# A change to a kernel

A Trainium2 kernel in raw Bass. Each change is traced through the code before it is run; then its result is given, and at the end why.

## The inputs

From the reference program:

~~~python
kernel_name = 'mk_conv_preact_d2_conv_nchw256_r4_9e6244'
_drawn_inputs = setup_inputs
def setup_inputs(seed: int=0):
    np.random.seed(seed)
    _w = jnp.asarray
    def _rec_inputs():
        import jax
        import jax.numpy as jnp
        _gk = jax.random.key(seed)
        x = -0.000125 + 0.9999 * jax.random.normal(jax.random.fold_in(_gk, 1), (2, 64, 64, 64), jnp.float32)
        return x
    x = _rec_inputs()
    def _L0_conv_setup():
        import jax, jax.numpy as jnp
        import numpy as np
        B, N, D = (2, 64, 64)
        key = jax.random.key(seed)
        ks = jax.random.split(key, 9)
        s = 1.0 / np.sqrt(D)
        return {'pair_repr': jax.random.normal(ks[0], (B, N, N, D), dtype=jnp.float32), 'Wa': jax.random.uniform(ks[1], (D, D), jnp.float32, -s, s), 'ba': jax.random.uniform(ks[2], (D,), jnp.float32, -s, s), 'Wb': jax.random.uniform(ks[3], (D, D), jnp.float32, -s, s), 'bb': jax.random.uniform(ks[4], (D,), jnp.float32, -s, s), 'Wg': jax.random.uniform(ks[5], (D, D), jnp.float32, -s, s), 'bg': jax.random.uniform(ks[6], (D,), jnp.float32, -s, s), 'Wo': jax.random.uniform(ks[7], (D, D), jnp.float32, -s, s), 'bo': jax.random.uniform(ks[8], (D,), jnp.float32, -s, s)}
    _L0_conv_all = _L0_conv_setup()
    _L0_conv_in = {k: v for k, v in _L0_conv_all.items() if k in ('Wa', 'ba', 'Wb', 'bb', 'Wg', 'bg', 'Wo', 'bo')}
    del _L0_conv_all
    def _L1_conv_setup():
        import jax, jax.numpy as jnp
        import numpy as np
        from jax import lax
        B, C, H, W = (8, 64, 32, 32)
        KS = 4
        key = jax.random.key(seed)
        x = jax.random.normal(key, (B, C, H, W), dtype=jnp.float32)
        k1 = jnp.array([1.0, 3.0, 3.0, 1.0], dtype=jnp.float32)
        k2 = jnp.outer(k1, k1)
        k2 = k2 / k2.sum() * 4.0
        filt = jnp.broadcast_to(k2[None, None, :, :], (C, 1, KS, KS)).astype(jnp.float32)
        return {'x': x, 'filt': filt}
    _L1_conv_all = _L1_conv_setup()
    _L1_conv_in = {k: v for k, v in _L1_conv_all.items() if k in ('filt',)}
    del _L1_conv_all
    return {'x': x, 'L0_conv_Wa': _L0_conv_in['Wa'], 'L0_conv_ba': _L0_conv_in['ba'], 'L0_conv_Wb': _L0_conv_in['Wb'], 'L0_conv_bb': _L0_conv_in['bb'], 'L0_conv_Wg': _L0_conv_in['Wg'], 'L0_conv_bg': _L0_conv_in['bg'], 'L0_conv_Wo': _L0_conv_in['Wo'], 'L0_conv_bo': _L0_conv_in['bo'], 'L1_conv_filt': _L1_conv_in['filt']}
def setup_inputs(seed=0):
    import zlib
    import numpy as np
    out = dict(_drawn_inputs(seed))
    spreads = {}
    factors = {}
    for name, (base, spread) in spreads.items():
        noise = np.random.default_rng([zlib.crc32(name.encode()), seed]).standard_normal(out[name].shape)
        drawn = base * np.exp(spread * noise) if base else spread * noise
        out[name] = jnp.asarray(drawn.astype(out[name].dtype))
    for name, factor in factors.items():
        out[name] = (out[name] * factor).astype(out[name].dtype)
    return out
~~~

## The kernel

This version passes the check below. Lines that stand in the diff are not repeated here, as marked.

~~~python
import numpy as np
# ... lines 2 to 47 stand in the diff
            return ctx.enter_context(nc.sbuf_tensor(name, shape, fp32))
        def pb(name, shape):
            return ctx.enter_context(nc.psum_tensor(name, shape, fp32))
# ... lines 51 to 109 stand in the diff
        a_done, abd_ready = sem("a_done"), sem("abd_ready")
        b_done, bsb_ready = sem("b_done"), sem("bsb_ready")
# ... lines 112 to 125 stand in the diff
            load_slab(0)
            sp.dma_start(par[:, 0:MASKS], params[:, 0:MASKS]).then_inc(masks_in, 16)
            load_nat(0)
            load_nat(1)
            sp.dma_start(par[:, MASKS:], params[:, MASKS:]).then_inc(params_in, 16)
            for w in range(1, WAVES):
# ... lines 132 to 180 stand in the diff
            normalise(1, range(GP, 2 * GP))
            inverse_root(1, 0, XJOBS[1])
            pool.wait_ge(params_in, 16)
            for g in range(GROUPS):
# ... lines 185 to 197 stand in the diff
        def _(act):
            act.wait_ge(half_set, 1)
            nc.scalar.activation(warm[:], half[:, 0:1], ACT.Sigmoid)
            act.wait_ge(scal_ready, 1)
# ... lines 202 to 208 stand in the diff
                nc.scalar.activation(rt[:, g, :], ps_t[:], ACT.Copy).then_inc(rt_ready, 1)
            def a_out(g):
                act.wait_ge(a_done, g + 1)
                if g >= 2:
                    act.wait_ge(ab_done, g - 1)
                src = ps_a[:].rearrange("p (c t j) -> p c t j", c=CH, t=2)
                for p2 in range(2):
                    for i2 in range(2):
                        last = nc.scalar.activation(
                            abd[64 * i2:64 * i2 + 64, g % 2, :, p2, i2, :],
                            src[64 * p2:64 * p2 + 64, :, i2, :], ACT.Identity,
                            bias=bcol[64 * p2:64 * p2 + 64, 0:1])
# ... lines 221 to 247 stand in the diff
            def link(ins):
                steps[0] += 1
                ins.then_inc(dve_step, 1)
                dve.wait_ge(dve_step, steps[0])
            products = [0]
# ... lines 253 to 402 stand in the diff
                    pe.wait_ge(norm_act, 1)
                pe.wait_ge(norm_pool, g + 1)
                if g >= 1:
                    pe.wait_ge(rt_ready, g)
                for c in range(CH):
                    p = g * GP + 2 * c
                    last = nc.tensor.transpose(ps_t[:, c * 128:(c + 1) * 128],
                                               xn[:, p:p + 2, :].rearrange("p n d -> p (n d)"), ident)
                last.then_inc(t_done, 1)
            def product_a(g):
                pe.wait_ge(rt_ready, g + 1)
                if g >= 1:
                    pe.wait_ge(abd_ready, g)
                nc.tensor.matmul(ps_a[:], W_A, rt[:, g, :], start=True, stop=True).then_inc(a_done, 1)
            def product_b(g):
                if g >= 1:
                    pe.wait_ge(bsb_ready, g)
                for c in range(CH):
                    last = nc.tensor.matmul(ps_b[:, c * 128:(c + 1) * 128], rt[:, g, c * 128:(c + 1) * 128], W_B,
                                            start=True, stop=True)
                last.then_inc(b_done, 1)
            def product_g(g):
                if g >= 1:
                    pe.wait_ge(gate_ready, g)
                nc.tensor.matmul(ps_g[:], W_G, rt[:, g, :], start=True, stop=True).then_inc(g_done, 1)
            def product_ab(g):
                pe.wait_ge(abd_ready, g + 1)
                pe.wait_ge(bsb_ready, g + 1)
                if g >= 1:
                    pe.wait_ge(zt_ready, g)
                for c in range(CH):
# ... lines 434 to 498 stand in the diff
            for n, a in arrays.items()]
    out = nc.dram_tensor("out", arrays["x"].shape, mybir.dt.float32, kind="ExternalOutput").ap()
    preact_pair_mix_blur(nc, *args, out)
    return _run(nc, [arrays], core_ids=[0]).results[0]["out"]
~~~

## The check

Each version is built for the chip and then run in the instruction-level simulator with its race detector on. The run must end, and the outputs must be finite and agree with the reference within bounds. A version can fail by a data race, a semaphore race, a deadlock, NaN or inf, wrong values, a read of memory that it has not written, or a refusal by the build. The simulator fills memory that was never written with NaN and refuses most reads of bytes that still belong to an earlier tile.

## Change 1, to the kernel above

~~~diff
--- before.py
+++ after.py
@@ -2,46 +2,45 @@
 import concourse.bass as bass
 from concourse import mybir
 from contextlib import ExitStack
-def shape_constants():
+BLOCKS = 8
+ROWS = 8
+CHUNKS = 8
+TAPS = 16
+def mask_columns():
     p = np.arange(128)
-    pair = (p % 32) // 2
-    ident = np.eye(128, dtype=np.float32)
-    average = (pair[:, None] == pair[None, :]).astype(np.float32) / 8
-    eighths = np.full((128, 128), 0.125, np.float32)
-    select = (pair[:, None] == np.arange(16)[None, :]).astype(np.float32)
-    return [average, eighths, select, ident]
-def parameter_rows(Wa, ba, Wb, bb, Wg, bg, Wo, bo, filt):
+    chunk = p // 16
+    average = (chunk[:, None] == chunk[None, :]) / 16.0
+    spread = np.full((128, 128), 1 / 16.0)
+    select = chunk[:, None] == np.arange(CHUNKS)[None, :]
+    last = p % BLOCKS == BLOCKS - 1
+    above = (p[:, None] == p[None, :] + 1) & ~last[None, :]
+    return [m.astype(np.float32) for m in (average, spread, select, np.eye(128), above, last[:, None])]
+def parameter_columns(Wa, ba, Wb, bb, Wg, bg, Wo, bo, filt):
     weights = np.zeros((128, 4, 128), np.float32)
     for n, m in enumerate((Wa, Wg, Wb, Wo)):
         weights[:64, n, :64] = m
         weights[64:, n, 64:] = m
     cols = np.tile(np.stack([ba, bg], axis=1), (2, 1))
     rows = np.tile(np.concatenate([bb, bo])[None, :], (128, 1))
-    taps = np.asarray(filt).reshape(2, 32, 16).transpose(1, 0, 2).reshape(32, 32)
-    return [weights.reshape(128, 512), cols, rows, np.tile(taps, (4, 1))]
+    taps = filt.reshape(2, CHUNKS, 2, 2, TAPS).transpose(1, 3, 0, 2, 4).reshape(16, 4 * TAPS)
+    return [weights.reshape(128, 512), cols, rows, np.repeat(taps, BLOCKS, axis=0)]
 def preact_pair_mix_blur(nc, x, params, out):
     fp32 = mybir.dt.float32
     ALU = mybir.AluOpType
     ACT = mybir.ActivationFunctionType
     B, C, H, D = x.shape
+    WP = 2 * CHUNKS
     PAIRS = B * C // 2
-    WAVES = 4
-    WP = PAIRS // WAVES
-    GP = 8
-    CH = GP // 2
+    WAVES = PAIRS // WP
+    CH = CHUNKS // 2
+    GP = 2 * CH
     GROUPS = PAIRS // GP
-    Q = 128 // (2 * WP)
-    ROWS = H // Q
-    SLABS = 2 * WP
     EPS = 1e-5
     x_nat = x.rearrange("b (g t) j d -> (t j) (b g) d", t=2)
-    mid = nc.dram_tensor("x1_scratch", (B, C, H, D), fp32, kind="Internal").ap()
-    mid_nat = mid.rearrange("b (g t) j d -> (t j) (b g) d", t=2)
-    def wave_of(t, w):
+    def slab_view(t, w, p2):
         b, h = divmod(w, WAVES // B)
-        return t[b, h * SLABS:(h + 1) * SLABS, :, :]
-    def slab_view(t, w):
-        return wave_of(t, w).rearrange("s (q r) d -> q s (r d)", q=Q)
+        return t[b, h * 2 * WP:(h + 1) * 2 * WP, :, :].rearrange(
+            "(c p t) (q r) d -> p c (t q) (r d)", p=2, t=2, q=BLOCKS)[p2]
     ctx = ExitStack()
     with ctx:
         def sb(name, shape):
@@ -51,59 +50,55 @@
         def sem(name):
             return ctx.enter_context(nc.semaphore(name))
         par = sb("par", [128, params.shape[1]])
-        ends = np.cumsum([0, 128, 128, WP, 128, 4 * 128, 2, 2 * D, 2 * 16]).tolist()
-        average, eighths, select, ident, wbd, bcol, brow, ftap = (
+        ends = np.cumsum([0, 128, 128, CHUNKS, 128, 128, 1, 4 * 128, 2, 2 * D, 4 * TAPS]).tolist()
+        average, spread, select, ident, above, last_block, wbd, bcol, brow, ftap = (
             par[:, a:b] for a, b in zip(ends, ends[1:]))
-        MASKS = ends[4]
+        MASKS = ends[6]
         W_A, W_G, W_B, W_O = (wbd[:, 128 * n:128 * n + 128] for n in range(4))
-        brow = brow.rearrange("p (n d) -> p n d", n=2)
-        ftap = ftap.rearrange("p (h k) -> p h k", h=2)
-        fsum = sb("fsum", [128, 2, 2])
-        xslab = sb("xslab", [128, WAVES, ROWS * D])
+        bb = brow[:, 0:D].rearrange("p (n d) -> p n d", n=1)
+        bo = brow[:, D:2 * D].rearrange("p (n d) -> p n d", n=1)
+        ftap = ftap.rearrange("p (n a b) -> p n a b", a=4, b=4)
+        own_taps = sb("own_taps", [128, 2, 2, 6])
+        xs = sb("xs", [128, WAVES, 2, ROWS, D])
         xnat = sb("xnat", [128, PAIRS, D])
         xn = sb("xn", [128, PAIRS, D])
-        xb = sb("xb", [128, PAIRS, D])
+        xb = sb("xb", [128, WAVES, 2, ROWS, D])
         rt = sb("rt", [128, GROUPS, CH * 128])
         abd = sb("abd", [128, 2, CH, 2, 2, 64])
-        bsb = sb("bsb", [128, GROUPS, CH, 128])
-        gate = sb("gate", [128, GROUPS, CH * 128])
-        zt = sb("zt", [128, GROUPS, CH * 128])
-        x1 = sb("x1", [128, PAIRS, D])
-        x1s = sb("x1s", [128, 2, ROWS + 1, D])
-        y = sb("y", [128, 2, ROWS, D])
-        stats = sb("stats", [128, 2, WAVES, 2, 6])
-        mv = sb("mv", [128, 2, WAVES, 2])
-        mean = sb("mean", [128, 2, WAVES])
-        dev = sb("dev", [128, 2, WAVES])
-        spread = sb("spread", [128, 2, WAVES])
-        veps = sb("veps", [128, 2, WAVES])
-        rstd = sb("rstd", [128, 2, WAVES])
-        nmr = sb("nmr", [128, 2, WAVES])
+        bsb = sb("bsb", [128, 2, CH, 128])
+        gate = sb("gate", [128, 2, CH * 128])
+        zt = sb("zt", [128, WAVES, ROWS, 128])
+        x1 = sb("x1", [128, WAVES, 2, ROWS + 1, D])
+        y = sb("y", [128, WAVES, 2, ROWS, D])
+        part = sb("part", [128, 2, WAVES, 2, 6])
+        mv = sb("mv", [128, 2, WAVES, 2, 2])
+        mean = sb("mean", [128, 2, WAVES, 2])
+        dev = sb("dev", [128, 2, WAVES, 2])
+        second = sb("second", [128, 2, WAVES, 2])
+        veps = sb("veps", [128, 2, WAVES, 2])
+        norm = sb("norm", [128, 2, WAVES, 2, 2])
+        sel = sb("sel", [128, WAVES * 4, CHUNKS])
+        scal = sb("scal", [128, WAVES, 2, 2, CHUNKS])
+        coef = sb("coef", [128, WAVES, 2, 6])
+        pad = sb("pad", [128, WAVES, 2])
+        half = sb("half", [128, 2 * WAVES])
         warm = sb("warm", [128, 1])
-        sel = sb("sel", [128, WAVES, 2, WP])
-        scal = sb("scal", [128, WAVES, 2, WP])
-        coef = sb("coef", [128, 2, 6])
-        half = sb("half", [128, WAVES])
         ps_t = pb("ps_t", [128, 512])
         ps_a = pb("ps_a", [128, 512])
         ps_b = pb("ps_b", [128, 512])
         ps_g = pb("ps_g", [128, 512])
         ps_ab = pb("ps_ab", [128, 512])
-        ps_o = pb("ps_o", [128, 512])
+        ps_o = pb("ps_o", [128, 1024])
         ps_s = pb("ps_s", [128, 512])
+        ps_stat, ps_row = ps_s[:, 0:128], ps_s[:, 128:256]
         masks_in, params_in = sem("masks_in"), sem("params_in")
-        slab_in = [sem(f"slab_in{w}") for w in range(WAVES)]
+        xs_in = [sem(f"xs_in{w}") for w in range(WAVES)]
         nat_in = [sem(f"nat_in{g}") for g in range(GROUPS)]
-        mid_out = [sem(f"mid_out{w}") for w in range(WAVES)]
-        mid_in = [sem(f"mid_in{w}") for w in range(WAVES)]
-        stored = [sem(f"stored{w}") for w in range(WAVES)]
-        half_set = sem("half_set")
-        abd_zeroed = sem("abd_zeroed")
+        stored = sem("stored")
+        half_set, abd_zeroed = sem("half_set"), sem("abd_zeroed")
         dve_step = sem("dve_step")
-        to_stat = sem("to_stat")
-        stat_done = sem("stat_done")
-        veps_done, rstd_done = sem("veps_done"), sem("rstd_done")
-        scal_ready = sem("scal_ready")
+        to_stat, stat_done = sem("to_stat"), sem("stat_done")
+        veps_done, rstd_done, scal_ready = sem("veps_done"), sem("rstd_done"), sem("scal_ready")
         norm_pool, norm_dve, norm_act = sem("norm_pool"), sem("norm_dve"), sem("norm_act")
         xb_ready = sem("xb_ready")
         t_done, rt_ready = sem("t_done"), sem("rt_ready")
@@ -112,14 +107,20 @@
         g_done, gate_ready = sem("g_done"), sem("gate_ready")
         ab_done, zt_ready = sem("ab_done"), sem("zt_ready")
         o_done, x1_ready = sem("o_done"), sem("x1_ready")
+        row_done, row_ready = sem("row_done"), sem("row_ready")
         coef_ready, base_ready, y_ready = sem("coef_ready"), sem("base_ready"), sem("y_ready")
         block = ctx.enter_context(nc.Block())
         XJOBS = [range(0, 1), range(1, 2), range(2, WAVES)]
         POOL0, DVE0, ACT0 = range(0, 3), range(3, 6), range(6, 8)
+        def scalar_of(p, k):
+            w, n = divmod(p, WP)
+            return scal[:, w, k, n % 2, n // 2:n // 2 + 1]
         @block.sync
         def _(sp):
             def load_slab(w):
-                sp.dma_start(xslab[:, w, :], slab_view(x, w)).then_inc(slab_in[w], 16)
+                for p2 in range(2):
+                    sp.dma_start(xs[:, w, p2, :, :].rearrange("p r d -> p (r d)"),
+                                 slab_view(x, w, p2)).then_inc(xs_in[w], 16)
             def load_nat(g):
                 sp.dma_start(xnat[:, g * GP:(g + 1) * GP, :],
                              x_nat[:, g * GP:(g + 1) * GP, :]).then_inc(nat_in[g], 16)
@@ -132,49 +133,31 @@
                 load_slab(w)
                 load_nat(2 * w)
                 load_nat(2 * w + 1)
-            def store(w):
-                sp.wait_ge(y_ready, w + 1)
-                sp.dma_start(slab_view(out, w),
-                             y[:, w % 2, :, :].rearrange("p r d -> p (r d)")).then_inc(stored[w], 16)
             for w in range(WAVES):
-                for n in range(2):
-                    g = 2 * w + n
-                    sp.wait_ge(x1_ready, g + 1)
-                    sp.dma_start(mid_nat[:, g * GP:(g + 1) * GP, :],
-                                 x1[:, g * GP:(g + 1) * GP, :]).then_inc(mid_out[w], 16)
-                    if n == 0 and w >= 2:
-                        store(w - 2)
-                sp.wait_ge(mid_out[w], 32)
-                if w >= 2:
-                    sp.wait_ge(y_ready, w - 1)
-                rows = wave_of(mid, w)
-                for q in range(Q):
-                    n = ROWS + 1 if q < Q - 1 else ROWS
-                    sp.dma_start(x1s[q * SLABS:(q + 1) * SLABS, w % 2, 0:n, :],
-                                 rows[:, q * ROWS:q * ROWS + n, :]).then_inc(mid_in[w], 16)
-            for w in range(WAVES - 2, WAVES):
-                store(w)
-            for w in range(WAVES):
-                sp.wait_ge(stored[w], 16)
+                for p2 in range(2):
+                    sp.wait_ge(y_ready, 2 * w + p2 + 1)
+                    sp.dma_start(slab_view(out, w, p2),
+                                 y[:, w, p2, :, :].rearrange("p r d -> p (r d)")).then_inc(stored, 16)
+            sp.wait_ge(stored, 16 * 2 * WAVES)
         @block.gpsimd
         def _(pool):
             nc.gpsimd.memset(half[:], -0.5).then_inc(half_set, 1)
             pool.wait_ge(half_set, 1)
             def inverse_root(job, k, ws):
                 pool.wait_ge(veps_done, job + 1)
-                nc.gpsimd.tensor_tensor(rstd[:, k, ws.start:ws.stop], veps[:, k, ws.start:ws.stop],
-                                        half[:, 0:len(ws)], ALU.pow).then_inc(rstd_done, 1)
+                v = veps[:, k, ws.start:ws.stop, :].rearrange("p w n -> p (w n)")
+                nc.gpsimd.tensor_tensor(norm[:, k, ws.start:ws.stop, 0, :], v.rearrange("p (w n) -> p w n", n=2),
+                                        half[:, 0:2 * len(ws)].rearrange("p (w n) -> p w n", n=2),
+                                        ALU.pow).then_inc(rstd_done, 1)
             def normalise(g, pairs):
                 pool.wait_ge(nat_in[g], 16)
                 for p in pairs:
-                    w, n = divmod(p, WP)
-                    last = nc.gpsimd.tensor_scalar(xn[:, p, :], xnat[:, p, :], scal[:, w, 0, n:n + 1],
-                                                   scal[:, w, 1, n:n + 1], ALU.mult, ALU.add)
+                    last = nc.gpsimd.tensor_scalar(xn[:, p, :], xnat[:, p, :], scalar_of(p, 0), scalar_of(p, 1),
+                                                   ALU.mult, ALU.add)
                 last.then_inc(norm_pool, 1)
-            def add_bo(g):
-                nc.gpsimd.tensor_tensor(
-                    xb[:, g * GP:(g + 1) * GP, :], xnat[:, g * GP:(g + 1) * GP, :],
-                    brow[:, 1:2, :].broadcast_to([128, GP, D]), ALU.add).then_inc(xb_ready, 1)
+            def add_bo(w, p2):
+                nc.gpsimd.tensor_tensor(xb[:, w, p2, :, :], xs[:, w, p2, :, :],
+                                        bo.broadcast_to([128, ROWS, D]), ALU.add).then_inc(xb_ready, 1)
             inverse_root(0, 0, XJOBS[0])
             pool.wait_ge(scal_ready, 1)
             normalise(0, POOL0)
@@ -185,13 +168,12 @@
                 if g + 2 < GROUPS:
                     pool.wait_ge(scal_ready, min((g + 2) // 2 + 1, 3))
                     normalise(g + 2, range((g + 2) * GP, (g + 3) * GP))
-                add_bo(g)
+                pool.wait_ge(xs_in[g // 2], 32)
+                add_bo(g // 2, g % 2)
                 if g == 0:
                     inverse_root(2, 0, XJOBS[2])
-                if g == 4:
-                    inverse_root(3, 1, range(0, 1))
-                if g == 6:
-                    inverse_root(4, 1, range(1, 2))
+                if g in (3, 5):
+                    inverse_root(3 + (g - 3) // 2, 1, range((g - 3) // 2, (g - 3) // 2 + 1))
             for w in range(2, WAVES):
                 inverse_root(3 + w, 1, range(w, w + 1))
         @block.scalar
@@ -202,7 +184,7 @@
             act.wait_ge(nat_in[0], 16)
             for p in ACT0:
                 last = nc.scalar.activation(xn[:, p, :], xnat[:, p, :], ACT.Identity,
-                                            bias=scal[:, 0, 1, p:p + 1], scale=scal[:, 0, 0, p:p + 1])
+                                            bias=scalar_of(p, 1), scale=scalar_of(p, 0))
             last.then_inc(norm_act, 1)
             def transposed_out(g):
                 act.wait_ge(t_done, g + 1)
@@ -221,27 +203,37 @@
                 last.then_inc(abd_ready, 1)
             def gate_out(g):
                 act.wait_ge(g_done, g + 1)
-                nc.scalar.activation(gate[:, g, :], ps_g[:], ACT.Sigmoid,
+                if g >= 2:
+                    act.wait_ge(zt_ready, g - 1)
+                nc.scalar.activation(gate[:, g % 2, :], ps_g[:], ACT.Sigmoid,
                                      bias=bcol[:, 1:2]).then_inc(gate_ready, 1)
+            def row_out(w):
+                act.wait_ge(row_done, w + 1)
+                act.wait_ge(to_stat, 3 * 3 + 2 * w + 2)
+                for p2 in range(2):
+                    nc.scalar.activation(x1[:, w, p2, ROWS, :], ps_row[:, p2 * D:(p2 + 1) * D], ACT.Identity,
+                                         bias=pad[:, w, p2:p2 + 1]).then_inc(row_ready, 1)
             def filter_base(w):
                 act.wait_ge(coef_ready, w + 1)
-                if w >= 2:
-                    act.wait_ge(stored[w - 2], 16)
-                nc.scalar.activation(y[:, w % 2, :, :], x1s[:, w % 2, 0:ROWS, :], ACT.Identity,
-                                     bias=coef[:, w % 2, 4:5], scale=coef[:, w % 2, 0:1]).then_inc(base_ready, 1)
+                for p2 in range(2):
+                    nc.scalar.activation(y[:, w, p2, :, :], x1[:, w, p2, 0:ROWS, :], ACT.Identity,
+                                         bias=coef[:, w, p2, 4:5], scale=coef[:, w, p2, 0:1]).then_inc(base_ready, 1)
             act.wait_ge(params_in, 16)
             act.wait_ge(abd_zeroed, 1)
             transposed_out(0)
             for g in range(GROUPS + 1):
-                if g >= 5 and g % 2 == 1:
-                    filter_base((g - 5) // 2)
                 if g < GROUPS:
                     a_out(g)
+                    if g >= 4 and g % 2 == 0:
+                        filter_base((g - 4) // 2)
                     gate_out(g)
                 if g + 1 < GROUPS:
                     transposed_out(g + 1)
-            for w in range(WAVES - 2, WAVES):
-                filter_base(w)
+                if g >= 3 and g % 2 == 1:
+                    row_out((g - 3) // 2)
+            filter_base(WAVES - 2)
+            row_out(WAVES - 1)
+            filter_base(WAVES - 1)
         @block.vector
         def _(dve):
             steps = [0]
@@ -253,150 +245,200 @@
             def product_done():
                 products[0] += 1
                 dve.wait_ge(stat_done, products[0])
-            def partition_stats(k, w, src):
-                for n in range(2):
-                    last = nc.vector.bn_stats(stats[:, k, w, n, :], src[:, n * 512:(n + 1) * 512])
+            def partition_stats(k, ws, src):
+                for w in ws:
+                    for p2 in range(2):
+                        last = nc.vector.bn_stats(part[:, k, w, p2, :], src(w, p2).rearrange("p r d -> p (r d)"))
                 link(last)
-                return nc.vector.bn_aggr(mv[:, k, w, :], stats[:, k, w, :, :].rearrange("p a b -> p (a b)"))
+                for w in ws:
+                    for p2 in range(2):
+                        last = nc.vector.bn_aggr(mv[:, k, w, p2, :], part[:, k, w, p2, :])
+                last.then_inc(to_stat, 1)
             def group_stats(k, ws):
                 s = slice(ws.start, ws.stop)
-                n = len(ws)
+                n = 2 * len(ws)
+                ps = ps_stat[:, 0:n].rearrange("p (w n) -> p w n", n=2)
                 product_done()
-                link(nc.vector.tensor_copy(mean[:, k, s], ps_s[:, 0:n]))
-                link(nc.vector.tensor_tensor(dev[:, k, s], mv[:, k, s, 0], mean[:, k, s], ALU.subtract))
-                link(nc.vector.tensor_tensor(dev[:, k, s], dev[:, k, s], dev[:, k, s], ALU.mult))
-                nc.vector.tensor_tensor(spread[:, k, s], dev[:, k, s], mv[:, k, s, 1], ALU.add).then_inc(to_stat, 1)
+                link(nc.vector.tensor_copy(mean[:, k, s, :], ps))
+                link(nc.vector.tensor_tensor(dev[:, k, s, :], mv[:, k, s, :, 0], mean[:, k, s, :], ALU.subtract))
+                link(nc.vector.tensor_tensor(dev[:, k, s, :], dev[:, k, s, :], dev[:, k, s, :], ALU.mult))
+                if k == 1:
+                    nc.vector.tensor_scalar(pad[:, ws.start, :], mean[:, 1, ws.start, :], last_block, None, ALU.mult)
+                nc.vector.tensor_tensor(second[:, k, s, :], dev[:, k, s, :], mv[:, k, s, :, 1],
+                                        ALU.add).then_inc(to_stat, 1)
+            def group_variance(k, ws):
+                s = slice(ws.start, ws.stop)
                 product_done()
-                nc.vector.tensor_scalar_add(veps[:, k, s], ps_s[:, 0:n], EPS).then_inc(veps_done, 1)
+                nc.vector.tensor_scalar_add(veps[:, k, s, :],
+                                            ps_stat[:, 0:2 * len(ws)].rearrange("p (w n) -> p w n", n=2),
+                                            EPS).then_inc(veps_done, 1)
             def minus_mean_rstd(job, k, ws):
                 s = slice(ws.start, ws.stop)
                 dve.wait_ge(rstd_done, job + 1)
-                link(nc.vector.scalar_tensor_tensor(nmr[:, k, s], mean[:, k, s], -1.0, rstd[:, k, s],
+                link(nc.vector.scalar_tensor_tensor(norm[:, k, s, 1, :], mean[:, k, s, :], -1.0, norm[:, k, s, 0, :],
                                                     ALU.mult, ALU.mult))
-            def select_pairs(ws):
+            def x_stats(ws):
                 for w in ws:
-                    nc.vector.tensor_scalar(sel[:, w, 0, :], select, rstd[:, 0, w:w + 1], None, ALU.mult)
-                    last = nc.vector.tensor_scalar(sel[:, w, 1, :], select, nmr[:, 0, w:w + 1], None, ALU.mult)
-                last.then_inc(to_stat, 1)
+                    dve.wait_ge(xs_in[w], 32)
+                partition_stats(0, ws, lambda w, p2: xs[:, w, p2, :, :])
+            def x_scalars(job):
+                ws = XJOBS[job]
+                minus_mean_rstd(job, 0, ws)
+                n = 4 * len(ws)
+                dve.wait_ge(masks_in, 16)
+                nc.vector.tensor_tensor(
+                    sel[:, 0:n, :],
+                    norm[:, 0, ws.start:ws.stop, :, :].rearrange("p w k (n o) -> p (w k n) o", o=1)
+                    .broadcast_to([128, n, CHUNKS]),
+                    select.rearrange("p (o c) -> p o c", o=1).broadcast_to([128, n, CHUNKS]),
+                    ALU.mult).then_inc(to_stat, 1)
             def scalars_out(ws):
                 product_done()
-                n = len(ws) * 2 * WP
-                nc.vector.tensor_copy(scal[:, ws.start:ws.stop, :, :].rearrange("p w k n -> p (w k n)"),
-                                      ps_s[:, 0:n]).then_inc(scal_ready, 1)
+                n = len(ws) * 4 * CHUNKS
+                nc.vector.tensor_copy(scal[:, ws.start:ws.stop, :, :, :].rearrange("p w k n c -> p (w k n c)"),
+                                      ps_stat[:, 0:n]).then_inc(scal_ready, 1)
             def b_out(g):
                 dve.wait_ge(b_done, g + 1)
+                if g >= 2:
+                    dve.wait_ge(ab_done, g - 1)
                 nc.vector.tensor_tensor(
-                    bsb[:, g, :, :].rearrange("p c (t l) -> p (c t) l", t=2),
+                    bsb[:, g % 2, :, :].rearrange("p c (t l) -> p (c t) l", t=2),
                     ps_b[:].rearrange("p (n l) -> p n l", l=D),
-                    brow[:, 0:1, :].broadcast_to([128, GP, D]), ALU.add).then_inc(bsb_ready, 1)
+                    bb.broadcast_to([128, GP, D]), ALU.add).then_inc(bsb_ready, 1)
             def z_out(g):
                 dve.wait_ge(gate_ready, g + 1)
                 dve.wait_ge(ab_done, g + 1)
-                nc.vector.tensor_tensor(zt[:, g, :], ps_ab[:], gate[:, g, :], ALU.mult).then_inc(zt_ready, 1)
-            def x1_out(g):
-                dve.wait_ge(o_done, g + 1)
-                dve.wait_ge(xb_ready, g + 1)
                 nc.vector.tensor_tensor(
-                    x1[:, g * GP:(g + 1) * GP, :], ps_o[:].rearrange("p (n e) -> p n e", e=D),
-                    xb[:, g * GP:(g + 1) * GP, :], ALU.add).then_inc(x1_ready, 1)
+                    zt[:, g // 2, :, 64 * (g % 2):64 * (g % 2 + 1)].rearrange("p r n -> p n r"),
+                    ps_ab[:].rearrange("p (n r) -> p n r", r=ROWS),
+                    gate[:, g % 2, :].rearrange("p (n r) -> p n r", r=ROWS), ALU.mult).then_inc(zt_ready, 1)
+            def x1_out(w, n):
+                dve.wait_ge(o_done, 2 * w + n + 1)
+                if n == 0:
+                    dve.wait_ge(xb_ready, 2 * w + 2)
+                rows = slice(n * ROWS // 2, (n + 1) * ROWS // 2)
+                nc.vector.tensor_tensor(
+                    x1[:, w, :, rows, :].rearrange("p n r d -> p r n d"),
+                    ps_o[:, 512 * n:512 * n + 512].rearrange("p (r n d) -> p r n d", n=2, d=D),
+                    xb[:, w, :, rows, :].rearrange("p n r d -> p r n d"), ALU.add).then_inc(x1_ready, 1)
             def filter_stats(w):
-                dve.wait_ge(mid_in[w], 16 * Q)
-                partition_stats(1, w, x1s[:, w % 2, 0:ROWS, :].rearrange("p r d -> p (r d)")).then_inc(to_stat, 1)
+                dve.wait_ge(x1_ready, 2 * w + 2)
+                partition_stats(1, range(w, w + 1), lambda w, p2: x1[:, w, p2, 0:ROWS, :])
             def filter_coefs(w):
-                h, r = w % 2, w % 2
                 minus_mean_rstd(3 + w, 1, range(w, w + 1))
-                nc.vector.tensor_copy(x1s[(Q - 1) * SLABS:128, r, ROWS, :],
-                                      mean[(Q - 1) * SLABS:128, 1, w:w + 1].broadcast_to([SLABS, D]))
-                nc.vector.tensor_scalar(coef[:, r, 4:6], fsum[:, h, :], nmr[:, 1, w:w + 1], None, ALU.mult)
-                taps = ftap[:, h, :].rearrange("p (a b) -> p a b", a=4)[:, 1:4:2, 1:4:2]
-                link(nc.vector.tensor_scalar(coef[:, r, 0:4].rearrange("p (a b) -> p a b", a=2), taps,
-                                             rstd[:, 1, w:w + 1], None, ALU.mult))
-                nc.vector.tensor_scalar_add(coef[:, r, 0:1], coef[:, r, 0:1], 1.0).then_inc(coef_ready, 1)
-            def filter_tap(w, n):
-                r = w % 2
-                whole, left, edge = y[:, r, :, :], y[:, r, :, 0:D - 1], y[:, r, :, D - 1:D]
-                here, below = x1s[:, r, 0:ROWS, :], x1s[:, r, 1:ROWS + 1, :]
+                h = w % 2
+                for k, cols in ((1, slice(4, 6)), (0, slice(0, 4))):
+                    n = cols.stop - cols.start
+                    last = nc.vector.tensor_tensor(
+                        coef[:, w, :, cols], own_taps[:, h, :, cols],
+                        norm[:, 1, w, k, :].rearrange("p (n o) -> p n o", o=1).broadcast_to([128, 2, n]), ALU.mult)
+                link(last)
+                nc.vector.tensor_scalar_add(coef[:, w, :, 0:1], coef[:, w, :, 0:1], 1.0).then_inc(coef_ready, 1)
+            def filter_tap(w, p2, n):
+                yw, c = y[:, w, p2, :, :], coef[:, w, p2, :]
+                left, edge = yw[:, :, 0:D - 1], yw[:, :, D - 1:D]
+                here, below = x1[:, w, p2, 0:ROWS, :], x1[:, w, p2, 1:ROWS + 1, :]
                 if n == 0:
-                    dve.wait_ge(base_ready, w + 1)
-                    link(nc.vector.scalar_tensor_tensor(left, here[:, :, 1:D], coef[:, r, 1:2], left,
-                                                        ALU.mult, ALU.add))
+                    dve.wait_ge(base_ready, 2 * w + p2 + 1)
+                    nc.vector.tensor_scalar(edge, edge, c[:, 5:6], None, ALU.add)
+                    link(nc.vector.scalar_tensor_tensor(left, here[:, :, 1:D], c[:, 1:2], left, ALU.mult, ALU.add))
                 elif n == 1:
-                    link(nc.vector.tensor_scalar(edge, edge, coef[:, r, 5:6], None, ALU.add))
-                    link(nc.vector.scalar_tensor_tensor(whole, below, coef[:, r, 2:3], whole, ALU.mult, ALU.add))
+                    dve.wait_ge(row_ready, 2 * w + p2 + 1)
+                    link(nc.vector.scalar_tensor_tensor(yw, below, c[:, 2:3], yw, ALU.mult, ALU.add))
                 else:
-                    nc.vector.scalar_tensor_tensor(left, below[:, :, 1:D], coef[:, r, 3:4], left, ALU.mult,
+                    nc.vector.scalar_tensor_tensor(left, below[:, :, 1:D], c[:, 3:4], left, ALU.mult,
                                                    ALU.add).then_inc(y_ready, 1)
             for r in range(2):
                 nc.vector.memset(abd[0:64, r, :, :, 1, :], 0.0)
                 last = nc.vector.memset(abd[64:128, r, :, :, 0, :], 0.0)
             last.then_inc(abd_zeroed, 1)
-            def x_stats(ws):
-                for w in ws:
-                    dve.wait_ge(slab_in[w], 16)
-                    last = partition_stats(0, w, xslab[:, w, :])
-                last.then_inc(to_stat, 1)
-            def x_scalars(job):
-                minus_mean_rstd(job, 0, XJOBS[job])
-                select_pairs(XJOBS[job])
             x_stats(XJOBS[0])
             group_stats(0, XJOBS[0])
-            dve.wait_ge(masks_in, 16)
+            group_variance(0, XJOBS[0])
             x_scalars(0)
             scalars_out(XJOBS[0])
             dve.wait_ge(scal_ready, 1)
             dve.wait_ge(nat_in[0], 16)
             for p in DVE0:
-                last = nc.vector.tensor_scalar(xn[:, p, :], xnat[:, p, :], scal[:, 0, 0, p:p + 1],
-                                               scal[:, 0, 1, p:p + 1], ALU.mult, ALU.add)
+                last = nc.vector.tensor_scalar(xn[:, p, :], xnat[:, p, :], scalar_of(p, 0), scalar_of(p, 1),
+                                               ALU.mult, ALU.add)
             last.then_inc(norm_dve, 1)
             x_stats(XJOBS[1])
             dve.wait_ge(params_in, 16)
-            for h in range(2):
-                taps = ftap[:, h, :].rearrange("p (a b) -> p a b", a=4)[:, 1:4:2, 1:4:2]
-                nc.vector.tensor_reduce(fsum[:, h, 0:1], taps, mybir.AxisListType.XY, ALU.add)
-                link(nc.vector.tensor_reduce(fsum[:, h, 1:2], taps[:, :, 1:2], mybir.AxisListType.XY, ALU.add))
-                link(nc.vector.tensor_scalar(fsum[:, h, 1:2], fsum[:, h, 1:2], -1.0, None, ALU.mult))
+            for n in range(4):
+                h, p2 = divmod(n, 2)
+                nc.vector.tensor_copy(own_taps[:, h, p2, 0:4].rearrange("p (a b) -> p a b", b=2),
+                                      ftap[:, n, 1:4:2, 1:4:2])
+                nc.vector.tensor_reduce(own_taps[:, h, p2, 4:5], ftap[:, n, 1:4:2, 1:4:2],
+                                        mybir.AxisListType.XY, ALU.add)
+                last = nc.vector.tensor_reduce(own_taps[:, h, p2, 5:6], ftap[:, n, 1:4:2, 3:4],
+                                               mybir.AxisListType.XY, ALU.add)
+            link(last)
+            link(nc.vector.tensor_scalar(own_taps[:, :, :, 5:6], own_taps[:, :, :, 5:6], -1.0, None, ALU.mult))
             for g in range(GROUPS + 1):
+                stat_w = (g - 3) // 2 if g >= 3 and g % 2 == 1 else None
+                tap_w = (g - 4) // 2 if g >= 4 and g % 2 == 0 else None
                 if g == 1:
                     x_stats(XJOBS[2])
-                if g >= 4 and g % 2 == 0:
-                    filter_stats((g - 4) // 2)
-                if g >= 5 and g % 2 == 1:
-                    filter_tap((g - 5) // 2, 0)
+                if stat_w is not None:
+                    filter_stats(stat_w)
+                if tap_w is not None:
+                    filter_coefs(tap_w)
                 if g < GROUPS:
                     b_out(g)
                 if g <= 1:
                     group_stats(0, XJOBS[g + 1])
-                if g >= 4 and g % 2 == 0:
-                    group_stats(1, range((g - 4) // 2, (g - 4) // 2 + 1))
-                if g >= 5 and g % 2 == 1:
-                    filter_tap((g - 5) // 2, 1)
-                if g >= 1:
-                    x1_out(g - 1)
+                    group_variance(0, XJOBS[g + 1])
+                if tap_w is not None and g < GROUPS:
+                    filter_tap(tap_w, 0, 0)
+                    filter_tap(tap_w, 0, 1)
+                if stat_w is not None:
+                    group_stats(1, range(stat_w, stat_w + 1))
+                if g >= 2 and g % 2 == 0:
+                    x1_out(g // 2 - 1, 0)
+                    if tap_w is not None and g < GROUPS:
+                        filter_tap(tap_w, 0, 2)
+                    x1_out(g // 2 - 1, 1)
                 if g <= 1:
                     x_scalars(g + 1)
-                if g >= 4 and g % 2 == 0:
-                    filter_coefs((g - 4) // 2)
                 if g < GROUPS:
+                    if tap_w is not None:
+                        filter_tap(tap_w, 1, 0)
                     z_out(g)
+                    if tap_w is not None:
+                        filter_tap(tap_w, 1, 1)
+                        filter_tap(tap_w, 1, 2)
                 if g <= 1:
                     scalars_out(XJOBS[g + 1])
-                if g >= 5 and g % 2 == 1:
-                    filter_tap((g - 5) // 2, 2)
-            for w in range(WAVES - 2, WAVES):
-                if w == WAVES - 1:
-                    filter_stats(w)
-                    group_stats(1, range(w, w + 1))
-                    filter_coefs(w)
+                if stat_w is not None:
+                    group_variance(1, range(stat_w, stat_w + 1))
+            w = WAVES - 1
+            filter_stats(w)
+            group_stats(1, range(w, w + 1))
+            for p2 in range(2):
                 for n in range(3):
-                    filter_tap(w, n)
+                    filter_tap(w - 1, p2, n)
+                if p2 == 0:
+                    group_variance(1, range(w, w + 1))
+            filter_coefs(w)
+            for p2 in range(2):
+                for n in range(3):
+                    filter_tap(w, p2, n)
         @block.tensor
         def _(pe):
             stat = [0]
             def stat_product(lhs, rhs, n):
                 stat[0] += 1
                 pe.wait_ge(to_stat, stat[0])
-                nc.tensor.matmul(ps_s[:, 0:n], lhs, rhs, start=True, stop=True).then_inc(stat_done, 1)
+                nc.tensor.matmul(ps_stat[:, 0:n], lhs, rhs, start=True, stop=True).then_inc(stat_done, 1)
+            def stats_of(k, ws, step):
+                s, n = slice(ws.start, ws.stop), 2 * len(ws)
+                if step == 0:
+                    stat_product(average, mv[:, k, s, :, 0], n)
+                elif step == 1:
+                    stat_product(average, second[:, k, s, :], n)
+                else:
+                    stat_product(spread, sel[:, 0:2 * n, :].rearrange("p n c -> p (n c)"), 2 * n * CHUNKS)
             def transposes(g):
                 if g == 0:
                     pe.wait_ge(norm_dve, 1)
@@ -434,65 +476,63 @@
                     for p2 in range(2):
                         last = nc.tensor.matmul(
                             ps_ab[64 * p2:64 * p2 + 64, c * 128:(c + 1) * 128],
-                            bsb[:, g, c, 64 * p2:64 * p2 + 64],
+                            bsb[:, g % 2, c, 64 * p2:64 * p2 + 64],
                             abd[:, g % 2, c, p2, :, :].rearrange("p t j -> p (t j)"), start=True, stop=True)
                 last.then_inc(ab_done, 1)
-            def product_o(g):
-                pe.wait_ge(zt_ready, g + 1)
-                if g >= 1:
-                    pe.wait_ge(x1_ready, g)
-                for c in range(CH):
-                    last = nc.tensor.matmul(ps_o[:, c * 128:(c + 1) * 128], zt[:, g, c * 128:(c + 1) * 128], W_O,
-                                            start=True, stop=True)
-                last.then_inc(o_done, 1)
-            def stats_of(k, ws, part):
-                s = slice(ws.start, ws.stop)
-                if part == 0:
-                    stat_product(average, mv[:, k, s, 0], len(ws))
-                elif part == 1:
-                    stat_product(average, spread[:, k, s], len(ws))
-                else:
-                    stat_product(eighths, sel[:, s, :, :].rearrange("p w k n -> p (w k n)"), len(ws) * 2 * WP)
+            def product_o(w):
+                pe.wait_ge(zt_ready, 2 * w + 2)
+                if w >= 1:
+                    pe.wait_ge(x1_ready, 2 * w)
+                for r in range(ROWS):
+                    last = nc.tensor.matmul(ps_o[:, r * 128:(r + 1) * 128],
+                                            zt[:, w, r, :], W_O, start=True, stop=True)
+                    if r % (ROWS // 2) == ROWS // 2 - 1:
+                        last.then_inc(o_done, 1)
+            def rows_below(w):
+                pe.wait_ge(x1_ready, 2 * w + 2)
+                if w >= 1:
+                    pe.wait_ge(row_ready, 2 * w)
+                nc.tensor.matmul(ps_row, above, x1[:, w, :, 0, :], start=True, stop=True).then_inc(row_done, 1)
             pe.wait_ge(masks_in, 16)
-            for part in range(3):
-                stats_of(0, XJOBS[0], part)
+            for step in range(3):
+                stats_of(0, XJOBS[0], step)
             transposes(0)
             pe.wait_ge(params_in, 16)
-            for g in range(GROUPS + 1):
-                wave = range((g - 4) // 2, (g - 4) // 2 + 1)
-                if g < GROUPS:
-                    product_a(g)
-                    product_b(g)
-                    product_g(g)
+            for g in range(GROUPS):
+                stat_w = range((g - 3) // 2, (g - 3) // 2 + 1) if g >= 3 and g % 2 == 1 else None
+                product_a(g)
+                product_b(g)
+                product_g(g)
                 if g <= 1:
                     stats_of(0, XJOBS[g + 1], 0)
+                if stat_w:
+                    stats_of(1, stat_w, 0)
                 if g + 1 < GROUPS:
                     transposes(g + 1)
                 if g <= 1:
                     stats_of(0, XJOBS[g + 1], 1)
-                if g >= 4 and g % 2 == 0:
-                    stats_of(1, wave, 0)
-                if g >= 1:
-                    product_o(g - 1)
-                if g >= 4 and g % 2 == 0:
-                    stats_of(1, wave, 1)
-                if g < GROUPS:
-                    product_ab(g)
+                if g >= 2 and g % 2 == 0:
+                    product_o(g // 2 - 1)
+                product_ab(g)
                 if g <= 1:
                     stats_of(0, XJOBS[g + 1], 2)
-            wave = range(WAVES - 1, WAVES)
-            stats_of(1, wave, 0)
-            stats_of(1, wave, 1)
+                if stat_w:
+                    stats_of(1, stat_w, 1)
+                    rows_below(stat_w.start)
+            w = WAVES - 1
+            product_o(w)
+            stats_of(1, range(w, w + 1), 0)
+            stats_of(1, range(w, w + 1), 1)
+            rows_below(w)
 def kernel(x, L0_conv_Wa, L0_conv_ba, L0_conv_Wb, L0_conv_bb, L0_conv_Wg, L0_conv_bg, L0_conv_Wo, L0_conv_bo,
            L1_conv_filt):
     import concourse.bacc as _bacc
     from concourse.bass_utils import run_bass_kernel_spmd as _run
-    c = np.ascontiguousarray
+    given = [np.asarray(a) for a in (L0_conv_Wa, L0_conv_ba, L0_conv_Wb, L0_conv_bb, L0_conv_Wg, L0_conv_bg,
+                                     L0_conv_Wo, L0_conv_bo, L1_conv_filt)]
     arrays = {
         "x": np.ascontiguousarray(x),
-        "params": np.ascontiguousarray(np.concatenate(
-            shape_constants() + parameter_rows(L0_conv_Wa, L0_conv_ba, L0_conv_Wb, L0_conv_bb, L0_conv_Wg,
-                                               L0_conv_bg, L0_conv_Wo, L0_conv_bo, L1_conv_filt), axis=1)),
+        "params": np.ascontiguousarray(np.concatenate(mask_columns() + parameter_columns(*given), axis=1)),
     }
     nc = _bacc.Bacc("TRN2", target_bir_lowering=False, num_devices=1)
     args = [nc.dram_tensor(n, a.shape, mybir.dt.from_np(a.dtype), kind="ExternalInput").ap()
~~~

### Trace

1. Hunks in order.
 - Host side: new masks `average`, `spread`, `select`, identity, `above`, `last_block`. Taps are laid out as 64 columns.
 - Views: `slab_view` takes `p2`. The DRAM scratch `mid` goes.
 - Buffers: `xs`, `xb`, `x1`, `y`, `zt` are held per wave. `bsb` and `gate` have two slots. `ps_o` spans two banks. `ps_s` is split into `ps_stat` (columns 0:128) and `ps_row` (128:256).
 - Semaphores: `xs_in`, one `stored`, `row_done` and `row_ready` are new. `mid_*` are removed.
 - Sync: two loads per slab and eight stores.
 - Pool: `norm` is written, and `add_bo` is per (w, p2).
 - ACT: `row_out`, and `filter_base` per p2.
 - DVE: statistics are split into `group_stats` and `group_variance`; `x1_out` and the taps are reordered.
 - PE: `product_o` per wave, plus `rows_below`.

2. Layout. `(c p t) (q r) d -> p c (t q) (r d)` puts c*16+t*8+q on the partition. `average` groups p//16, which is 2 channels by 8 blocks at 1/16. Taps `transpose(1, 3, 0, 2, 4)` then repeat 8 give (c, t, q) rows with columns (h, p2, tap), matching `divmod(n, 2)`. The ends are 0, 128, 256, 264, 392, 520, 521, 1033, so `MASKS` = 521 covers all six masks. The layout agrees.

3. Space. Seven buffers of 4096 floats (`xs`, `xnat`, `xn`, `xb`, `rt`, `zt`, `y`), plus `x1` 4608, `abd` 2048, `bsb` and `gate` 1024 each, `par` 1227 and under 700 of small ones make about 39,300 floats, or 157 KB, below 208 KiB. PSUM is 5+2+1 = 8 banks.

4. Is the value path right? `z_out` sends column c*128+t*64+q*8+r to row r, position 64*(g%2)+c*16+t*8+q. `product_o` then yields partition (c, t, q), columns (r, p2, e), and `x1_out` reads `"p (r n d)"` with n = p2. For m not in the last block, `above` gives row m+1. The last block gets 0 plus `pad`, the mean, which normalises to 0. `own_taps` column 5 is minus the sum of column 3, as the old `fsum` was. The values hold.

5. Statistic counts. Jobs 0 to 2 use `to_stat` 1 to 9. Wave w uses 10+2w and 11+2w. PE counts the same: g=0 takes 4, 5, 6; g=1 takes 7, 8, 9; g=3 takes 10, 11; g=5 takes 12, 13; g=7 takes 14, 15; the tail takes 16, 17. ACT's `3 * 3 + 2 * w + 2` is 11 for w=0, the increment on `second`, issued after `pad` on the in-order DVE. Counts close.

6. Is there a cycle? At g=3 DVE's `group_variance` needs product 11, after `product_ab(3)`, which needs `zt_ready` 3, already given. Pool's `inverse_root(3...)` at g=3 needs `veps_done` 4, while PE's `transposes(5)` needs `norm_pool` 6, given earlier in that Pool trip. At g=4 `filter_tap(0, 0, 0)` needs `base_ready` 1; ACT reaches it after `a_out(4)`, which needs `ab_done` 3. `x1_out(1, 0)` needs `xb_ready` 4, from Pool g=3 before the root. In the tail ACT runs `filter_base(2)` (coef 3 from DVE g=8), `row_out(3)`, `filter_base(3)`, and PE's `rows_below(3)` needs `row_ready` 6, given by ACT at g=7. No cycle appears.

7. Slot reuse. `gate_out(g)` waits `zt_ready` g-1; `b_out(g)` waits `ab_done` g-1. `sel` is rewritten only after `scalars_out` has waited for its product. `product_o(w)` waits `x1_ready` 2w, and its halves lie in separate banks, each with its own `o_done`. These close.

8. Removed waits. `mid_in`, `mid_out` and per-slot `stored` guarded scratch and two-slot `y`. With `y` and `x1` per wave there is no reuse, and `filter_stats` waits `x1_ready` 2w+2 for DVE's own write. `stored` is waited only at the total 128. `xs_in[w]` is waited at 32, the full sum of two DMAs.

9. The shared bank `ps_s`. PE at g=3 issues `stats_of(1, stat_w, 1)`, which increments `stat_done` to 11, then at once `rows_below(0)`: `pe.wait_ge(x1_ready, 2 * w + 2)` was met at g=2, and w=0 has no row wait. So the matmul writes columns 128:256 of `ps_s`. DVE meanwhile passes `product_done()` at 11 and runs `tensor_scalar_add(veps..., ps_stat[:, 0:2]...)` on columns 0:2 of the same bank, same partitions. Does any semaphore separate them? `veps_done` is awaited only by Pool, and `rows_below` waits on nothing later than `to_stat` 11. They are unordered, and the stat product itself releases both. The Trainium skill's PSUM page says engines collide per bank and quadrant even at disjoint columns, and asks for guarding by bank.

10. Do later waves differ? For w=1, `row_ready` 2 is old, so the same pair is open at g=5, g=7 and the tail. ACT's `row_out(w)` read is likewise unordered with DVE's `group_variance(w)` read. In the tail, `stats_of(1, 3, 0)` waits `to_stat` 16, which does not imply `row_out(2)` is finished, since the wave 2 taps come after `filter_stats(3)`. For waves 0 and 1 the taps' `row_ready` waits precede the next `filter_stats`, so that second case closes there.

11. Operand shapes. `mv[:, k, s, :, 0]` and `x1[:, w, :, 0, :]` are moving operands with two free dims against a flat output of equal count (2 or 4, and 128). `x1_out` uses three free dims, which fits three-dimensional patterns. The Trainium skill does not say that the flat output is refused.

12. Weighing. Values, counts, slots and space close by bytes. One fault remains: PE's write of `ps_row` against DVE's read of `ps_stat` in one bank, released by the same product with nothing between, at every wave from g=3. The bytes are disjoint, so values would survive a check by bytes; a check by bank reports it. The forecast is a PSUM bank conflict, with a pass as the main alternative.

Verdict before the run: it fails with a data race (chance of passing: 42 in 100).

### Result

The version failed with a data race.

~~~text
PsumBankConflict: PSUM bank conflict (core 0): DVE READ(ps_s) and the earlier PE WRITE(ps_s) both use PSUM bank 7, partitions 0-31, and nothing orders them: the earlier instruction is PE instruction #96 and engine DVE is only synchronized with PE instructions through #95.
Prior Instruction I-792 :  PE Matmult wait:S[x1_ready]>=2 out=[dt.float32@ps_s_set+128:[[512, 128], [1, 128]]] in=[dt.float32@x1_set:[[4608, 128], [576, 2], [1, 64]], dt.float32@par_set+392:[[1227, 128], [1, 128]]] start_tensor_calc=True stop_tensor_calc=True tile_size=(128, 128) tile_position=(0, 0)  update:S[row_done]++1
Current Instruction I-462 : DVE TensorScalarPtr wait:S[stat_done]>=11 out=[dt.float32@veps_set+8:[[16, 128], [1, 2]]] in=[dt.float32@ps_s_set:[[512, 128], [1, 2]], 0.00001] op0=AluOpType.add reverse0=False op1=AluOpType.bypass reverse1=False apply_transpose=False is_tensor_scalar_addr=False is_scalar_tensor_tensor=False is_tensor_tensor_scan=False negate_second_output=False  update:S[veps_done]++1
~~~

## Trying a fix

Step 9 found this: PE #96 is `rows_below(0)` writing `ps_row`; DVE's I-462 reads `ps_stat` after `stat_done` 11, both in bank 7. Step 10's tail pair, `row_out(2)` against `stats_of(1, 3, 0)`, needs its own wait. PSUM's eight banks are full, and here ordering is to separate them.

~~~diff
--- before.py
+++ after.py
@@ -493,4 +493,5 @@
                 if w >= 1:
                     pe.wait_ge(row_ready, 2 * w)
+                pe.wait_ge(veps_done, 4 + w)
                 nc.tensor.matmul(ps_row, above, x1[:, w, :, 0, :], start=True, stop=True).then_inc(row_done, 1)
             pe.wait_ge(masks_in, 16)
@@ -522,4 +523,5 @@
             w = WAVES - 1
             product_o(w)
+            pe.wait_ge(row_ready, 2 * w)
             stats_of(1, range(w, w + 1), 0)
             stats_of(1, range(w, w + 1), 1)
~~~

`veps_done` 4+w comes from `group_variance(1, w)`'s read, so the row write, and `row_out(w)` behind it, follow that read. In the tail `row_ready` 6 ends `row_out(2)` before bank 7 is rewritten. The risk is a cycle: DVE reaches each variance on products PE issued earlier, and ACT gives `row_ready` 6 in trip 7, so none is seen. A fault hidden behind this one, in values or another bank, remains possible. Chance of passing: 85 in 100.

The patched version passed the check.

The run confirms that the two waits together end the report, without a deadlock or wrong values; it was not made on a chip. The patch cures the fault and keeps the change's layout. It gives up the overlap of the row product, and of `row_out(w)` behind it, with the variance read, and that of the tail's statistics product with `row_out(2)`. Both waits also hold back what follows them in PE's queue, such as `product_a(4)` behind `rows_below(0)`. No version with the first wait alone was run, so that only the code speaks for the need of the tail wait.

## Why change 1 failed

What decides is the bank: by the Trainium skill's PSUM page two engines must not meet in one bank and quadrant, whatever the columns. A wait on one product's count does not cover the next product in PE's queue. The earlier kernel had no row product; `ps_s` held only statistics products, each read before the next.

A chip would be harmed when the accesses overlap: by that page the hardware does not arbitrate, raises `PSUM_COLLISION`, and colliding reads mostly return wrong data.

The trace in hindsight. The forecast was right, and by the right cause: step 9 decided it, with the pair, wave and count that were reported. Three wordings are false. Step 8's "per-slot `stored`": the old list had one semaphore per wave, four in all. Step 9's "the stat product itself releases both", repeated in step 12: `stat_done` releases only DVE, while `rows_below` follows in PE's queue and waits `x1_ready`. Step 12's "One fault remains" leaves out the pairs that step 10 had found open: ACT's row read beside DVE's statistics read, and the tail's statistics product beside `row_out(2)`. No run reported these; they follow from the code. The patched version orders both: the `veps_done` wait holds back the row product and so ACT's read of it, and the `row_ready` wait holds back the tail's product. The pass settles step 11's operand shapes for the build and simulator.

To carry over. When a new matmul result is placed in unused columns of a PSUM bank that is already in use, check that the new write and the new result's reads are each ordered against every access of another engine, read or write, to the same bank and quadrant; disjoint columns do not help, and a semaphore from the product just before says nothing about the next one.
